# Start-up phase of the adapter and LoRA kernel: activation loads, early hi/lo splits, and evacuation and transposition of the first batch's product

A Trainium2 kernel in raw Bass, reviewed for correctness before it was run.

## The reference

~~~python
import numpy as np
import jax
import jax.numpy as jnp
def _softmax(x, axis=-1):
    return jax.nn.softmax(x, axis=axis)
def _gelu(x):
    return jax.nn.gelu(x, approximate=True)
def _silu(x):
    return jax.nn.silu(x)
def _sigmoid(x):
    return jax.nn.sigmoid(x)
def _layernorm(x, axis=-1, eps=1e-05):
    m = jnp.mean(x, axis=axis, keepdims=True)
    v = jnp.var(x, axis=axis, keepdims=True)
    return (x - m) / jnp.sqrt(v + eps)
def _scatter_add(tgt, idx, src, axis=0):
    return tgt.at[idx].add(src)
def _segment_sum(src, seg, n):
    return jax.ops.segment_sum(src, seg, n)
kernel_name = 'mk_adaln_ffn_d1_seqx_r8_a91e5d'
def setup_inputs(seed: int=0):
    np.random.seed(seed)
    _w = jnp.asarray
    def _rec_inputs():
        import jax
        import jax.numpy as jnp
        _rk = jax.random.key(seed)
        x = -7.109e-05 + 0.9999 * jax.random.normal(jax.random.fold_in(_rk, 1), (8, 128, 512), jnp.float32)
        _lenS = 128 - jax.random.randint(jax.random.fold_in(_rk, 7), (8,), 0, max(1, 128 // 4) + 1, jnp.int32)
        _lenS2 = 128 - jax.random.randint(jax.random.fold_in(_rk, 8), (8,), 0, max(1, 128 // 4) + 1, jnp.int32)
        itok_B_1_14 = jax.random.randint(jax.random.fold_in(_rk, 11), (8,), 1, 15, jnp.int32)
        return (x, itok_B_1_14)
    x, itok_B_1_14 = _rec_inputs()
    def _L0_cond_setup():
        import jax, jax.numpy as jnp
        import numpy as np
        B, S, D_IN = (8, 256, 512)
        A, D_OUT = (16, 512)
        key = jax.random.key(seed)
        k1, k2, k3 = jax.random.split(key, 3)
        x = jax.random.normal(k1, (B, S, D_IN), dtype=jnp.float32)
        weight = jax.random.normal(k2, (A, D_OUT, D_IN), dtype=jnp.float32) * 0.02
        adapter_ids = jax.random.randint(k3, (B,), 0, A, dtype=jnp.int64)
        return {'x': x, 'weight': weight, 'adapter_ids': adapter_ids}
    _L0_cond_all = _L0_cond_setup()
    _L0_cond_in = {k: v for k, v in _L0_cond_all.items() if k in ('weight',)}
    del _L0_cond_all
    def _L0_ffn_setup():
        import jax, jax.numpy as jnp
        import numpy as np
        IMAGE_START_POS = 34
        Q_START = IMAGE_START_POS + 72 + 1
        Q_END = -1
        LORA_ALPHA = 32
        LORA_RANK = 16
        SCALING = LORA_ALPHA / LORA_RANK
        key = jax.random.key(seed)
        ks = jax.random.split(key, 7)
        B_, S, D, O, E, R = (4, 256, 512, 512, 8, LORA_RANK)
        s = 0.02
        return {'x': jax.random.normal(ks[0], (B_, S, D), jnp.float32), 'W': jax.random.normal(ks[1], (O, D), jnp.float32) * s, 'b': jax.random.normal(ks[2], (O,), jnp.float32) * s, 'A': jax.random.normal(ks[3], (E, R, D), jnp.float32) * s, 'B': jax.random.normal(ks[4], (E, O, R), jnp.float32) * s, 'router_W': jax.random.normal(ks[5], (E, D), jnp.float32) * s, 'router_b': jax.random.normal(ks[6], (E,), jnp.float32) * s}
    _L0_ffn_all = _L0_ffn_setup()
    _L0_ffn_in = {k: v for k, v in _L0_ffn_all.items() if k in ('W', 'b', 'A', 'B', 'router_W', 'router_b')}
    del _L0_ffn_all
    return {'x': x, 'itok_B_1_14': itok_B_1_14, 'L0_cond_weight': _L0_cond_in['weight'], 'L0_ffn_W': _L0_ffn_in['W'], 'L0_ffn_b': _L0_ffn_in['b'], 'L0_ffn_A': _L0_ffn_in['A'], 'L0_ffn_B': _L0_ffn_in['B'], 'L0_ffn_router_W': _L0_ffn_in['router_W'], 'L0_ffn_router_b': _L0_ffn_in['router_b']}
def reference(x, itok_B_1_14, L0_cond_weight, L0_ffn_W, L0_ffn_b, L0_ffn_A, L0_ffn_B, L0_ffn_router_W, L0_ffn_router_b):
    import jax
    import jax.numpy as jnp
    def _L0_cond_ref(x, weight, adapter_ids):
        import jax, jax.numpy as jnp
        import numpy as np
        B, S, D_IN = (8, 256, 512)
        A, D_OUT = (16, 512)
        w = weight[adapter_ids]
        return jnp.einsum('bij,bkj->bik', x, w)
    def _L0_ffn_ref(x, W, b, A, B, router_W, router_b):
        import jax, jax.numpy as jnp
        import numpy as np
        IMAGE_START_POS = 34
        Q_START = IMAGE_START_POS + 72 + 1
        Q_END = -1
        LORA_ALPHA = 32
        LORA_RANK = 16
        SCALING = LORA_ALPHA / LORA_RANK
        x_q = x[:, Q_START:Q_END, :]
        q = x_q.mean(axis=1)
        logits = q @ router_W.T + router_b
        routing = jax.nn.softmax(logits, axis=-1)
        base = x @ W.T + b
        t = jnp.einsum('bsd,erd->bser', x, A)
        lora = jnp.einsum('bser,eor,be->bso', t, B, routing) * SCALING
        return base + lora
    x = x + _L0_ffn_ref(_L0_cond_ref(x, L0_cond_weight, itok_B_1_14), L0_ffn_W, L0_ffn_b, L0_ffn_A, L0_ffn_B, L0_ffn_router_W, L0_ffn_router_b)
    return x
_drawn_inputs = setup_inputs
def setup_inputs(seed=0):
    import zlib
    import numpy as np
    out = dict(_drawn_inputs(seed))
    spreads = {}
    factors = {'L0_ffn_b': 2.909,
     'L0_ffn_A': 4.662,
     'L0_ffn_B': 4.658,
     'L0_ffn_router_W': 8.0,
     'L0_ffn_router_b': 8.0}
    for name, (base, spread) in spreads.items():
        noise = np.random.default_rng([zlib.crc32(name.encode()), seed]).standard_normal(out[name].shape)
        drawn = base * np.exp(spread * noise) if base else spread * noise
        out[name] = jnp.asarray(drawn.astype(out[name].dtype))
    for name, factor in factors.items():
        out[name] = (out[name] * factor).astype(out[name].dtype)
    return out
~~~

## The kernel before

This version passed the check below.

~~~python
from contextlib import ExitStack
import concourse.bass as bass
from concourse import mybir
P = 128
F32 = mybir.dt.float32
F32R = mybir.dt.float32r
BF16 = mybir.dt.bfloat16
ALU = mybir.AluOpType
ACT = mybir.ActivationFunctionType
AX = mybir.AxisListType
Q_START, Q_END = 107, 127
LORA_SCALE = 2.0
CONSTS = 44
def adapter_lora_kernel(nc, xT0, xT1, xT, ids, wcT, rest0, rest1, rest2, rest3, out):
    _, _, _, C, S = xT.shape
    ALONE = 2 + xT1.shape[0]
    PAIRS = xT.shape[0] + ALONE // 2
    B = 2 * PAIRS
    D = C * P
    NADAPT = wcT.shape[0]
    E = (CONSTS - C) // (C + 1)
    R = P // E
    FIRST = CONSTS + 2 * D
    SECOND = FIRST + 2 * D
    THIRD = SECOND + 2 * D
    N2 = 2 * S
    RAW = 3
    WARM_UPS = 11
    ON_PE = 4
    EARLY = ((0, 1), (0, 3), (1, 1), (1, 2), (1, 3))
    T = 32
    NT = P // T
    assert S == P and C == 4 and B == 8
    with ExitStack() as ctx:
        def sb(name, shape, dt=F32):
            return ctx.enter_context(nc.sbuf_tensor(name, shape, dt))
        def psum(name):
            return ctx.enter_context(nc.psum_tensor(name, [P, D], F32))
        def sem(name):
            return ctx.enter_context(nc.semaphore(name))
        xT_raw = sb("xT_raw", [P, B, C, S])
        wc_raw = sb("wc_raw", [P, B, C, D])
        rest_raw = sb("rest_raw", [P, THIRD])
        xT_hi = [sb(f"xT_hi{n}", [P, C, S], F32R) for n in range(2)]
        xT_lo = [sb(f"xT_lo{n}", [P, C, S], F32R) for n in range(2)]
        wc_hi = [sb(f"wc_hi{n}", [P, C, D], F32R) for n in range(2)]
        wc_lo = [sb(f"wc_lo{n}", [P, C, D], F32R) for n in range(2)]
        az_hi = sb("az_hi", [P, C + 1, C, P], F32R)
        az_lo = sb("az_lo", [P, C + 1, C, P], F32R)
        b_hi = sb("b_hi", [P, D], F32R)
        b_lo = sb("b_lo", [P, D], F32R)
        ident = sb("ident", [P, P])
        ones = sb("ones", [P, P])
        mask = sb("mask", [P, E])
        warm = sb("warm", [P, D], BF16)
        junk = sb("junk", [P, 1])
        y_sb = sb("y_sb", [P, D])
        y_turn = [sb(f"y_turn{n}", [P, NT, C, T]) for n in range(2)]
        yT_raw = [sb(f"yT_raw{n}", [P, NT, C, T]) for n in range(2)]
        yT_hi = [sb(f"yT_hi{n}", [P, C, 2, S], F32R) for n in range(2)]
        yT_lo = [sb(f"yT_lo{n}", [P, C, 2, S], F32R) for n in range(2)]
        q = sb("q", [P, 2, C])
        prod = sb("prod", [P, 2, C, E])
        part = sb("part", [P, 2, E])
        logit = sb("logit", [P, 2, E])
        nmax = sb("nmax", [P, 2])
        expd = sb("expd", [P, 2, E])
        esum = sb("esum", [P, 2])
        rsum = sb("rsum", [P, 2])
        picked = sb("picked", [P, 2, E])
        rout = sb("rout", [P, 2])
        tsT_hi = sb("tsT_hi", [P, 2, S], F32R)
        tsT_lo = sb("tsT_lo", [P, 2, S], F32R)
        o_sb = sb("o_sb", [P, PAIRS, C, 2, S])
        ps_y = psum("ps_y")
        ps_yT = psum("ps_yT")
        ps_t = psum("ps_t")
        ps_l = psum("ps_l")
        ps_o = [psum(f"ps_o{c}") for c in range(C)]
        rw = rest_raw[:, 0:C * E]
        rbias = rest_raw[:, C * E:C * E + E]
        bias = rest_raw[:, C * E + E:CONSTS]
        az_at = [CONSTS, CONSTS + D, FIRST, SECOND, SECOND + D]
        az_raw = [rest_raw[:, n:n + D] for n in az_at]
        b_raw = rest_raw[:, FIRST + D:SECOND]
        x_half_in = [[sem(f"x{b}_in{n}") for n in range(2)] for b in range(2)]
        x_in = [None] * 2 + [sem(f"x{b}_in") for b in range(2, ALONE)] + [sem(f"x_pair{g}_in") for g in range(ALONE // 2, PAIRS)]
        wc_in = [[sem(f"wc{b}_in{n}") for n in range(2)] for b in range(B)]
        rest_in = [sem(f"rest{n}_in") for n in range(4)]
        stored = [sem(f"stored{g}") for g in range(PAIRS - 1)]
        last_stored = [sem(f"last_stored{c}") for c in range(C)]
        warm_ready = sem("warm_ready")
        ident_zeroed = sem("ident_zeroed")
        ident_ready = sem("ident_ready")
        mask_set = sem("mask_set")
        mask_ready = sem("mask_ready")
        ones_ready = sem("ones_ready")
        az_hi_ready = sem("az_hi_ready")
        az_lo_ready = sem("az_lo_ready")
        b_hi_ready = sem("b_hi_ready")
        b_lo_ready = sem("b_lo_ready")
        xT_hi_ready = sem("xT_hi_ready")
        xT_lo_ready = sem("xT_lo_ready")
        wc_hi_ready = sem("wc_hi_ready")
        wc_lo_ready = sem("wc_lo_ready")
        early_x_hi_ready = sem("early_x_hi_ready")
        early_x_lo_ready = sem("early_x_lo_ready")
        early_wc_hi_ready = sem("early_wc_hi_ready")
        early_wc_lo_ready = sem("early_wc_lo_ready")
        y_done = sem("y_done")
        y_copied = sem("y_copied")
        y_turned = sem("y_turned")
        yT_in = [sem(f"yT{b}_in") for b in range(ON_PE, B)]
        yT_done = sem("yT_done")
        yT_hi_ready = sem("yT_hi_ready")
        yT_lo_ready = sem("yT_lo_ready")
        q_ready = sem("q_ready")
        prod_ready = sem("prod_ready")
        part_ready = sem("part_ready")
        logit_done = sem("logit_done")
        logit_ready = sem("logit_ready")
        nmax_ready = sem("nmax_ready")
        exp_ready = sem("exp_ready")
        rsum_ready = sem("rsum_ready")
        rout_ready = sem("rout_ready")
        t_done = sem("t_done")
        tsT_hi_ready = sem("tsT_hi_ready")
        tsT_lo_ready = sem("tsT_lo_ready")
        o_done = [sem(f"o_done{c}") for c in range(C)]
        o_ready = [sem(f"o_ready{c}") for c in range(C)]
        HALF = C // 2
        def flat(t):
            return t.rearrange("p c s -> p (c s)")
        def per_chunk(t):
            return t.rearrange("p (c s) -> p c s", c=C)
        def half_of(h):
            return slice(HALF * h, HALF * (h + 1))
        def x_arrived(b):
            return x_in[b if b < ALONE else b // 2 + ALONE // 2]
        def y_bank(b):
            return ps_yT if b >= ON_PE and b % 2 else ps_y
        def halves_split(b, h):
            return 2 * (b - RAW) + h + 1
        def move_blocks(queue, b, parts=range(NT)):
            queue.wait_ge(y_turned, b - ON_PE + 1)
            for n in parts:
                queue.dma_start(yT_raw[b % 2][:, n].rearrange("p c s -> p (c s)"),
                                y_turn[b % 2][n * T:(n + 1) * T].rearrange("p k c s -> p k (c s)"))\
                    .then_inc(yT_in[b - ON_PE], 16)
        block = ctx.enter_context(nc.Block())
        @block.sync
        def _(sp):
            _, a = nc.values_load_multi_w_load_instructions(
                ids, engines=[mybir.EngineType.SP], min_val=0, max_val=NADAPT - 1,
                skip_runtime_bounds_check_because="each load of an adapter checks its own address against the table")
            def load_wc(b, h):
                sp.dma_start(wc_raw[:, b, half_of(h), :].rearrange("p c o -> p (c o)"),
                             wcT[bass.ds(a[b], 1), h].rearrange("a p c o -> (a p) (c o)"))\
                    .then_inc(wc_in[b][h], 16)
            def load_x_half(b, h):
                sp.dma_start(flat(xT_raw[:, b, half_of(h), :]), xT0[b, h]).then_inc(x_half_in[b][h], 16)
            def load_x(b):
                sp.dma_start(flat(xT_raw[:, b]), xT1[b - 2]).then_inc(x_arrived(b), 16)
            def load_x_pair(g):
                sp.dma_start(xT_raw[:, 2 * g:2 * g + 2].rearrange("p b c s -> p (b c s)"),
                             xT[g - ALONE // 2].rearrange("p b c s -> p (b c s)")).then_inc(x_arrived(2 * g), 16)
            def load_rest(n, rest, cols):
                sp.dma_start(rest_raw[:, cols], rest).then_inc(rest_in[n], 16)
            load_wc(0, 0)
            load_x_half(0, 1)
            load_wc(0, 1)
            load_x_half(1, 0)
            load_wc(1, 0)
            load_x_half(1, 1)
            load_wc(1, 1)
            load_x(2)
            load_wc(2, 0)
            load_rest(0, rest0, slice(0, CONSTS + D))
            load_wc(2, 1)
            load_x(3)
            load_rest(1, rest1, slice(CONSTS + D, FIRST))
            load_rest(2, rest2, slice(FIRST, SECOND))
            load_rest(3, rest3, slice(SECOND, THIRD))
            load_wc(3, 0)
            load_wc(3, 1)
            for g in range(ALONE // 2, PAIRS):
                load_x_pair(g)
                for b in (2 * g, 2 * g + 1):
                    load_wc(b, 0)
                    load_wc(b, 1)
            def store(g):
                for c in range(C):
                    sp.wait_ge(o_ready[c], g + 1)
                sp.dma_start(out[g], o_sb[:, g].rearrange("p c b s -> p c (b s)")).then_inc(stored[g], 16)
            for g in range(1, PAIRS - 1):
                store(g - 1)
                move_blocks(sp, 2 * g + 2)
                move_blocks(sp, 2 * g + 3, range(NT if g == 1 else HALF))
            store(PAIRS - 2)
            for c in range(C):
                sp.wait_ge(o_ready[c], PAIRS)
                sp.dma_start(out[PAIRS - 1, :, c], o_sb[:, PAIRS - 1, c].rearrange("p b s -> p (b s)"))\
                    .then_inc(last_stored[c], 16)
            for g in range(PAIRS - 1):
                sp.wait_ge(stored[g], 16)
            for c in range(C):
                sp.wait_ge(last_stored[c], 16)
        @block.gpsimd
        def _(pool):
            nc.gpsimd.memset(ident[:], 0.0).then_inc(ident_zeroed, 1)
            nc.gpsimd.memset(mask[:], LORA_SCALE).then_inc(mask_set, 1)
            nc.gpsimd.memset(ones[:], 1.0).then_inc(ones_ready, 1)
            pool.wait_ge(ident_zeroed, 1)
            nc.gpsimd.affine_select(out=ident[:], in_=ident[:], compare_op=ALU.not_equal, fill=1.0, base=0,
                                    pattern=[[-1, P]], channel_multiplier=1).then_inc(ident_ready, 1)
            pool.wait_ge(mask_set, 1)
            nc.gpsimd.affine_select(out=mask[:], in_=mask[:], compare_op=ALU.is_ge, fill=0.0, base=0,
                                    pattern=[[-R, E]], channel_multiplier=1).then_inc(mask_set, 1)
            pool.wait_ge(mask_set, 2)
            nc.gpsimd.affine_select(out=mask[:], in_=mask[:], compare_op=ALU.is_ge, fill=0.0, base=R - 1,
                                    pattern=[[R, E]], channel_multiplier=-1).then_inc(mask_ready, 1)
        @block.scalar
        def _(act):
            copy = nc.scalar.copy
            def hi_az(n):
                act.wait_ge(rest_in[(0, 1, 2, 3, 3)[n]], 16)
                copy(flat(az_hi[:, n]), az_raw[n]).then_inc(az_hi_ready, 1)
            def hi_b():
                act.wait_ge(rest_in[2], 16)
                copy(b_hi[:], b_raw).then_inc(b_hi_ready, 1)
            def copy_y(b, bank):
                act.wait_ge(y_done, b + 1)
                copy(y_sb.rearrange("p (c t k) -> p c t k", c=C, k=NT),
                     bank[:].rearrange("p (c k t) -> p c t k", c=C, k=NT)).then_inc(y_copied, 1)
            def hi_yT(b):
                if b < ON_PE:
                    act.wait_ge(yT_done, b + 1)
                    copy(yT_hi[b // 2 % 2][:, :, b % 2, :], per_chunk(ps_yT[:])).then_inc(yT_hi_ready, 1)
                else:
                    act.wait_ge(yT_in[b - ON_PE], 16 * NT)
                    copy(yT_hi[b // 2 % 2][:, :, b % 2, :].rearrange("p c (n s) -> p c n s", n=NT),
                         yT_raw[b % 2].rearrange("p n c s -> p c n s")).then_inc(yT_hi_ready, 1)
            def hi_x(b):
                act.wait_ge(x_arrived(b), 16)
                copy(flat(xT_hi[b % 2]), flat(xT_raw[:, b])).then_inc(xT_hi_ready, 1)
            def hi_wc(b):
                for h in range(2):
                    act.wait_ge(wc_in[b][h], 16)
                    copy(flat(wc_hi[b % 2][:, half_of(h), :]), flat(wc_raw[:, b, half_of(h), :]))\
                        .then_inc(wc_hi_ready, 1)
            def hi_x_early(b, c):
                act.wait_ge(x_half_in[b][c // HALF], 16)
                copy(xT_hi[b][:, c, :], xT_raw[:, b, c, :]).then_inc(early_x_hi_ready, 1)
            def hi_wc_early(b, c):
                act.wait_ge(wc_in[b][c // HALF], 16)
                copy(wc_hi[b][:, c, :], wc_raw[:, b, c, :]).then_inc(early_wc_hi_ready, 1)
            def exponent(g):
                act.wait_ge(nmax_ready, g + 1)
                for i in range(2):
                    nc.scalar.activation(expd[:, i, :], logit[:, i, :], ACT.Exp, bias=nmax[:, i:i + 1], scale=1.0,
                                         accum_out=esum[:, i:i + 1]).then_inc(exp_ready, 1)
            def hi_tsT(g):
                act.wait_ge(rout_ready, 2 * g + 2)
                act.wait_ge(t_done, g + 1)
                for i in range(2):
                    nc.scalar.activation(tsT_hi[:, i, :], ps_t[:, i * S:(i + 1) * S], ACT.Copy,
                                         scale=rout[:, i:i + 1]).then_inc(tsT_hi_ready, 1)
            act.wait_ge(ident_ready, 1)
            act.dma_start(flat(xT_raw[:, 0, half_of(0), :]), xT0[0, 0]).then_inc(x_half_in[0][0], 16)
            act.wait_ge(warm_ready, 1)
            nc.scalar.activation(junk[:], warm[:, 0:1], ACT.Exp)
            for b, c in EARLY[:3]:
                hi_x_early(b, c)
                hi_wc_early(b, c)
            copy_y(0, ps_y)
            for b, c in EARLY[3:]:
                hi_x_early(b, c)
                hi_wc_early(b, c)
            hi_yT(0)
            copy_y(1, ps_o[3])
            hi_az(0)
            hi_yT(1)
            hi_x(3)
            hi_az(1)
            copy_y(2, ps_y)
            hi_az(2)
            exponent(0)
            hi_b()
            hi_az(3)
            hi_tsT(0)
            hi_yT(2)
            hi_wc(3)
            hi_az(4)
            hi_x(4)
            hi_wc(4)
            copy_y(3, ps_y)
            hi_x(5)
            hi_yT(3)
            hi_wc(5)
            for g in range(1, PAIRS - 1):
                exponent(g)
                hi_tsT(g)
                if g == PAIRS - 2:
                    move_blocks(act, B - 1, range(HALF, NT))
                for b in (2 * g + 4, 2 * g + 5):
                    if b < B:
                        act.wait_ge(y_done, b - 1)
                        hi_x(b)
                        hi_wc(b)
                    hi_yT(b - 2)
            exponent(PAIRS - 1)
            hi_tsT(PAIRS - 1)
        @block.vector
        def _(dve):
            tt = nc.vector.tensor_tensor
            stt = nc.vector.scalar_tensor_tensor
            def lo_az(n):
                dve.wait_ge(az_hi_ready, n + 1)
                tt(flat(az_lo[:, n]), az_raw[n], flat(az_hi[:, n]).bitcast(F32), ALU.subtract)\
                    .then_inc(az_lo_ready, 1)
            def lo_b():
                dve.wait_ge(b_hi_ready, 1)
                tt(b_lo[:], b_raw, b_hi[:].bitcast(F32), ALU.subtract).then_inc(b_lo_ready, 1)
            def lo_x(b):
                dve.wait_ge(xT_hi_ready, b - RAW + 1)
                tt(flat(xT_lo[b % 2]), flat(xT_raw[:, b]), flat(xT_hi[b % 2]).bitcast(F32), ALU.subtract)\
                    .then_inc(xT_lo_ready, 1)
            def lo_wc(b, halves=range(2)):
                for h in halves:
                    part_h = half_of(h)
                    dve.wait_ge(wc_hi_ready, halves_split(b, h))
                    tt(flat(wc_lo[b % 2][:, part_h, :]), flat(wc_raw[:, b, part_h, :]),
                       flat(wc_hi[b % 2][:, part_h, :]).bitcast(F32), ALU.subtract).then_inc(wc_lo_ready, 1)
            def lo_early(n):
                b, c = EARLY[n]
                dve.wait_ge(early_x_hi_ready, n + 1)
                tt(xT_lo[b][:, c, :], xT_raw[:, b, c, :], xT_hi[b][:, c, :].bitcast(F32), ALU.subtract)\
                    .then_inc(early_x_lo_ready, 1)
                dve.wait_ge(early_wc_hi_ready, n + 1)
                tt(wc_lo[b][:, c, :], wc_raw[:, b, c, :], wc_hi[b][:, c, :].bitcast(F32), ALU.subtract)\
                    .then_inc(early_wc_lo_ready, 1)
            def lo_yT(b):
                pair, i = b // 2 % 2, b % 2
                dve.wait_ge(yT_hi_ready, b + 1)
                if b < ON_PE:
                    tt(yT_lo[pair][:, :, i, :], per_chunk(ps_yT[:]), yT_hi[pair][:, :, i, :].bitcast(F32),
                       ALU.subtract).then_inc(yT_lo_ready, 1)
                    nc.vector.tensor_reduce(q[:, i, :], per_chunk(ps_yT[:])[:, :, Q_START:Q_END], AX.X, ALU.add)\
                        .then_inc(q_ready, 1)
                else:
                    tt(yT_lo[pair][:, :, i, :].rearrange("p c (n s) -> p c n s", n=NT),
                       yT_raw[i].rearrange("p n c s -> p c n s"),
                       yT_hi[pair][:, :, i, :].rearrange("p c (n s) -> p c n s", n=NT).bitcast(F32),
                       ALU.subtract).then_inc(yT_lo_ready, 1)
                    nc.vector.tensor_reduce(q[:, i, :], yT_raw[i][:, NT - 1, :, Q_START - S + T:Q_END - S + T], AX.X,
                                            ALU.add).then_inc(q_ready, 1)
            def turn(b):
                dve.wait_ge(y_done, b + 1)
                nc.vector.transpose(y_turn[b % 2].rearrange("p k c s -> p c k s"), y_bank(b)[:].rearrange(
                    "p (c k s) -> p c k s", c=C, k=NT)).then_inc(y_turned, 1)
            def router_parts(g):
                dve.wait_ge(q_ready, 2 * g + 2)
                tt(prod[:].rearrange("p b c e -> p (b c) e"),
                   q[:].rearrange("p b c -> p (b c)").unsqueeze(2).to_broadcast([P, 2 * C, E]),
                   rw.unsqueeze(1).to_broadcast([P, 2, C * E]).rearrange("p b (c e) -> p b c e", c=C), ALU.mult)\
                    .then_inc(prod_ready, 1)
                dve.wait_ge(prod_ready, g + 1)
                nc.vector.tensor_reduce(part[:], prod[:].rearrange("p b c e -> p b e c"), AX.X, ALU.add)\
                    .then_inc(part_ready, 1)
            def logits(g):
                dve.wait_ge(logit_done, g + 1)
                stt(out=logit[:], in0=ps_l[:, 0:2 * E].rearrange("p (b e) -> p b e", b=2),
                    scalar=1.0 / (Q_END - Q_START), in1=rbias.unsqueeze(1).to_broadcast([P, 2, E]), op0=ALU.mult,
                    op1=ALU.add).then_inc(logit_ready, 1)
                dve.wait_ge(logit_ready, g + 1)
                nc.vector.tensor_reduce(nmax[:], logit[:], AX.X, ALU.max, negate=True).then_inc(nmax_ready, 1)
            def routing(g):
                dve.wait_ge(exp_ready, 2 * g + 2)
                nc.vector.reciprocal(rsum[:], esum[:]).then_inc(rsum_ready, 1)
                dve.wait_ge(rsum_ready, g + 1)
                for i in range(2):
                    stt(out=picked[:, i, :], in0=expd[:, i, :], scalar=rsum[:, i:i + 1], in1=mask[:], op0=ALU.mult,
                        op1=ALU.mult, accum_out=rout[:, i:i + 1]).then_inc(rout_ready, 1)
            def lo_tsT(g):
                dve.wait_ge(tsT_hi_ready, 2 * g + 2)
                for i in range(2):
                    stt(out=tsT_lo[:, i, :], in0=ps_t[:, i * S:(i + 1) * S], scalar=rout[:, i:i + 1],
                        in1=tsT_hi[:, i, :].bitcast(F32), op0=ALU.mult, op1=ALU.subtract).then_inc(tsT_lo_ready, 1)
            def finish(g, c):
                dve.wait_ge(o_done[c], g + 1)
                stt(out=o_sb[:, g, c], in0=ps_o[c][:, 0:N2].rearrange("p (b s) -> p b s", b=2),
                    scalar=bias[:, c:c + 1], in1=xT_raw[:, 2 * g:2 * g + 2, c, :], op0=ALU.add, op1=ALU.add)\
                    .then_inc(o_ready[c], 1)
            nc.vector.memset(warm[:], 0.0).then_inc(warm_ready, 1)
            for n in range(len(EARLY)):
                lo_early(n)
            lo_yT(0)
            lo_az(0)
            lo_yT(1)
            dve.wait_ge(rest_in[0], 16)
            router_parts(0)
            lo_x(3)
            lo_az(1)
            logits(0)
            lo_az(2)
            dve.wait_ge(mask_ready, 1)
            routing(0)
            lo_b()
            lo_az(3)
            lo_tsT(0)
            lo_yT(2)
            lo_wc(3)
            lo_az(4)
            for b in range(2):
                for h in range(2):
                    dve.wait_ge(x_half_in[b][h], 16)
            finish(0, 0)
            finish(0, 1)
            lo_x(4)
            lo_wc(4)
            lo_yT(3)
            finish(0, 2)
            lo_x(5)
            finish(0, 3)
            for g in range(1, PAIRS):
                ahead = 2 * g + 2 < B
                router_parts(g)
                if ahead:
                    if g == 1:
                        lo_wc(2 * g + 3, (0,))
                    turn(2 * g + 2)
                    lo_wc(2 * g + 3, (1,))
                logits(g)
                routing(g)
                lo_tsT(g)
                if ahead:
                    turn(2 * g + 3)
                if 2 * g + 4 < B:
                    lo_x(2 * g + 4)
                    lo_wc(2 * g + 4)
                if ahead:
                    lo_yT(2 * g + 2)
                for c in range(3):
                    finish(g, c)
                if 2 * g + 5 == B - 1:
                    lo_wc(2 * g + 5, (0,))
                if ahead:
                    lo_yT(2 * g + 3)
                if 2 * g + 5 == B - 1:
                    lo_x(2 * g + 5)
                if g < PAIRS - 1:
                    finish(g, 3)
            finish(PAIRS - 1, 3)
        @block.tensor
        def _(pe):
            mm = nc.tensor.matmul
            def y_raw(b, c, bank):
                if b < 2 and c % HALF == 0:
                    pe.wait_ge(x_half_in[b][c // HALF], 16)
                elif c == 0:
                    pe.wait_ge(x_arrived(b), 16)
                if c % HALF == 0:
                    pe.wait_ge(wc_in[b][c // HALF], 16)
                last = mm(bank[:], xT_raw[:, b, c, :], wc_raw[:, b, c, :], start=(c == 0), stop=(c == C - 1))
                if c == C - 1:
                    last.then_inc(y_done, 1)
            def y_early(b, c, bank):
                n = EARLY.index((b, c)) + 1
                pe.wait_ge(early_x_lo_ready, n)
                pe.wait_ge(early_wc_hi_ready, n)
                mm(bank[:], xT_hi[b][:, c, :], wc_hi[b][:, c, :], start=False, stop=False)
                mm(bank[:], xT_lo[b][:, c, :], wc_hi[b][:, c, :], start=False, stop=False)
                pe.wait_ge(early_wc_lo_ready, n)
                last = mm(bank[:], xT_hi[b][:, c, :], wc_lo[b][:, c, :], start=False, stop=(c == C - 1))
                if c == C - 1:
                    last.then_inc(y_done, 1)
            def y_split(b, c):
                i = b % 2
                if c == 0:
                    pe.wait_ge(xT_lo_ready, b - RAW + 1)
                if c % HALF == 0:
                    pe.wait_ge(wc_lo_ready, halves_split(b, c // HALF))
                bank = y_bank(b)
                mm(bank[:], xT_hi[i][:, c, :], wc_hi[i][:, c, :], start=(c == 0), stop=False)
                mm(bank[:], xT_hi[i][:, c, :], wc_lo[i][:, c, :], start=False, stop=False)
                last = mm(bank[:], xT_lo[i][:, c, :], wc_hi[i][:, c, :], start=False, stop=(c == C - 1))
                if c == C - 1:
                    last.then_inc(y_done, 1)
            def transpose_y(b):
                pe.wait_ge(y_copied, b + 1)
                if b > 0:
                    pe.wait_ge(q_ready, b)
                for c in range(C):
                    last = nc.tensor.transpose(ps_yT[:, c * S:(c + 1) * S], y_sb[:, c * P:(c + 1) * P], ident[:])
                last.then_inc(yT_done, 1)
            def products(g, n, bank, stop):
                pair = g % 2
                for c in range(C):
                    for k, (stat, mov) in enumerate(((az_hi, yT_hi), (az_lo, yT_hi), (az_hi, yT_lo))):
                        last = mm(bank[:, 0:N2], stat[:, n, c, :], mov[pair][:, c].rearrange("p b s -> p (b s)"),
                                  start=(c == 0 and k == 0), stop=(stop and c == C - 1 and k == 2))
                return last
            def project_t(g):
                pe.wait_ge(yT_lo_ready, 2 * g + 2)
                products(g, 0, ps_t, True).then_inc(t_done, 1)
            def base(g, c):
                if g > 0:
                    pe.wait_ge(o_ready[c], g)
                products(g, c + 1, ps_o[c], False)
            def lora(g, c):
                pe.wait_ge(tsT_lo_ready, 2 * g + 2)
                cols = slice(c * P, (c + 1) * P)
                for k, (stat, mov) in enumerate(((b_hi, tsT_hi), (b_lo, tsT_hi), (b_hi, tsT_lo))):
                    last = mm(ps_o[c][:, 0:N2], stat[:, cols], mov[:].rearrange("p b s -> p (b s)"), start=False,
                              stop=(k == 2))
                last.then_inc(o_done[c], 1)
            def logits(g):
                pe.wait_ge(part_ready, g + 1)
                mm(ps_l[:, 0:2 * E], ones[:], part[:].rearrange("p b e -> p (b e)"), start=True, stop=True)\
                    .then_inc(logit_done, 1)
            pe.wait_ge(warm_ready, 1)
            for _ in range(WARM_UPS):
                mm(ps_l[:], warm[:, 0:P], warm[:], start=True, stop=True)
            y_raw(0, 0, ps_y)
            y_early(0, 1, ps_y)
            y_raw(0, 2, ps_y)
            y_early(0, 3, ps_y)
            y_raw(1, 0, ps_o[3])
            y_early(1, 1, ps_o[3])
            pe.wait_ge(ident_ready, 1)
            transpose_y(0)
            y_early(1, 2, ps_o[3])
            y_early(1, 3, ps_o[3])
            for c in range(C):
                y_raw(2, c, ps_y)
                if c == 0:
                    transpose_y(1)
            pe.wait_ge(ones_ready, 1)
            logits(0)
            pe.wait_ge(az_lo_ready, 1)
            project_t(0)
            pe.wait_ge(az_lo_ready, 2)
            base(0, 0)
            transpose_y(2)
            pe.wait_ge(az_lo_ready, 3)
            base(0, 1)
            pe.wait_ge(b_lo_ready, 1)
            lora(0, 0)
            lora(0, 1)
            pe.wait_ge(az_lo_ready, 4)
            base(0, 2)
            lora(0, 2)
            for c in range(C):
                y_split(3, c)
            pe.wait_ge(az_lo_ready, 5)
            base(0, 3)
            transpose_y(3)
            lora(0, 3)
            for c in range(C):
                y_split(4, c)
            project_t(1)
            logits(1)
            base(1, 0)
            pe.wait_ge(q_ready, 4)
            for c in range(C):
                y_split(5, c)
            base(1, 1)
            lora(1, 0)
            lora(1, 1)
            for c in range(2, C):
                base(1, c)
                lora(1, c)
            pe.wait_ge(y_turned, 1)
            for c in range(C):
                y_split(6, c)
            project_t(2)
            logits(2)
            pe.wait_ge(y_turned, 2)
            for c in range(C):
                y_split(7, c)
            base(2, 0)
            base(2, 1)
            lora(2, 0)
            lora(2, 1)
            for c in range(2, C):
                base(2, c)
                lora(2, c)
            g = PAIRS - 1
            project_t(g)
            logits(g)
            for c in range(3):
                base(g, c)
            for c in range(3):
                lora(g, c)
            base(g, 3)
            lora(g, 3)
def kernel(x, itok_B_1_14, L0_cond_weight, L0_ffn_W, L0_ffn_b, L0_ffn_A, L0_ffn_B, L0_ffn_router_W,
           L0_ffn_router_b):
    import numpy as np
    import concourse.bacc as bacc
    from concourse.bass_utils import run_bass_kernel_spmd
    x, wc, w, bias, a, b, rw, rb = (np.asarray(v) for v in (
        x, L0_cond_weight, L0_ffn_W, L0_ffn_b, L0_ffn_A, L0_ffn_B, L0_ffn_router_W, L0_ffn_router_b))
    nb, s, d = x.shape
    c = d // P
    e, r, _ = a.shape
    def contraction_first(m):
        m = np.moveaxis(m.reshape(*m.shape[:-1], c, P), (-1, -2), (-3, -2))
        return np.ascontiguousarray(m)
    def turned(m):
        axis = m.ndim - 3
        m = m.reshape(*m.shape[:axis], 4, 32, *m.shape[axis + 1:])
        return np.ascontiguousarray(np.swapaxes(m, axis, axis + 1)).reshape(*m.shape[:axis], P, *m.shape[axis + 2:])
    az = np.concatenate([a.reshape(e * r, d), w]).reshape(c + 1, P, d)
    consts = np.concatenate([turned(contraction_first(rw)).reshape(P, c * e), np.broadcast_to(rb.reshape(1, e), (P, e)),
                             bias.reshape(c, P).T], axis=1)
    xT = contraction_first(x).reshape(nb, P, c, s)
    azT = turned(contraction_first(az)).reshape(c + 1, P, d)
    bT = b.transpose(0, 2, 1).reshape(e * r, d)
    wcT = contraction_first(wc).reshape(-1, P, 2, c // 2, d).transpose(0, 2, 1, 3, 4)
    arrays = {
        "xT0": np.ascontiguousarray(xT[:2].reshape(2, P, 2, c // 2 * s).transpose(0, 2, 1, 3)),
        "xT1": xT[2:4].reshape(2, P, c * s),
        "xT": np.ascontiguousarray(xT[4:].reshape(-1, 2, P, c, s).transpose(0, 2, 1, 3, 4)),
        "ids": np.ascontiguousarray(np.asarray(itok_B_1_14).reshape(1, nb)),
        "wcT": np.ascontiguousarray(wcT),
        "rest0": np.concatenate([consts, azT[0]], axis=1),
        "rest1": azT[1],
        "rest2": np.concatenate([azT[2], bT], axis=1),
        "rest3": np.concatenate([azT[3], azT[4]], axis=1),
    }
    nc = bacc.Bacc("TRN2", target_bir_lowering=False, num_devices=1)
    args = [nc.dram_tensor(f"in_{n}_dram", v.shape, mybir.dt.from_np(v.dtype), kind="ExternalInput").ap()
            for n, v in arrays.items()]
    out = nc.dram_tensor("out_0_dram", (nb // 2, P, c, 2 * s), F32, kind="ExternalOutput").ap()
    adapter_lora_kernel(nc, *args, out)
    got = run_bass_kernel_spmd(nc, [{f"in_{n}_dram": v for n, v in arrays.items()}], core_ids=[0])
    outT = got.results[0]["out_0_dram"].reshape(nb // 2, P, c, 2, s)
    return np.ascontiguousarray(outT.transpose(0, 3, 4, 2, 1).reshape(nb, s, d))
~~~

## The change

The change shortens the path to the first transposed product. Activations of the first four batches now arrive as one DMA each. The early float32r splits cover the odd chunks of batches 0 and 1 plus one chunk of batch 2, and one strided instruction splits both odd x chunks of a batch. Batch 0's product leaves PSUM in two halves, the first through ScalarE and the second through VectorE, so that TensorE can start transposing sooner. TensorE transposes batch 0 before it begins batch 1.

~~~diff
--- before.py
+++ after.py
@@ -10,11 +10,11 @@
 AX = mybir.AxisListType
 Q_START, Q_END = 107, 127
 LORA_SCALE = 2.0
 CONSTS = 44
-def adapter_lora_kernel(nc, xT0, xT1, xT, ids, wcT, rest0, rest1, rest2, rest3, out):
+def adapter_lora_kernel(nc, xT0, xT, ids, wcT, rest0, rest1, rest2, rest3, out):
     _, _, _, C, S = xT.shape
-    ALONE = 2 + xT1.shape[0]
+    ALONE = xT0.shape[0]
     PAIRS = xT.shape[0] + ALONE // 2
     B = 2 * PAIRS
     D = C * P
     NADAPT = wcT.shape[0]
@@ -26,9 +26,9 @@
     N2 = 2 * S
     RAW = 3
     WARM_UPS = 11
     ON_PE = 4
-    EARLY = ((0, 1), (0, 3), (1, 1), (1, 2), (1, 3))
+    EARLY = ((0, 1), (0, 3), (1, 1), (1, 3), (2, 1))
     T = 32
     NT = P // T
     assert S == P and C == 4 and B == 8
     with ExitStack() as ctx:
@@ -82,10 +82,9 @@
         bias = rest_raw[:, C * E + E:CONSTS]
         az_at = [CONSTS, CONSTS + D, FIRST, SECOND, SECOND + D]
         az_raw = [rest_raw[:, n:n + D] for n in az_at]
         b_raw = rest_raw[:, FIRST + D:SECOND]
-        x_half_in = [[sem(f"x{b}_in{n}") for n in range(2)] for b in range(2)]
-        x_in = [None] * 2 + [sem(f"x{b}_in") for b in range(2, ALONE)] + [sem(f"x_pair{g}_in") for g in range(ALONE // 2, PAIRS)]
+        x_in = [sem(f"x{b}_in") for b in range(ALONE)] + [sem(f"x_pair{g}_in") for g in range(ALONE // 2, PAIRS)]
         wc_in = [[sem(f"wc{b}_in{n}") for n in range(2)] for b in range(B)]
         rest_in = [sem(f"rest{n}_in") for n in range(4)]
         stored = [sem(f"stored{g}") for g in range(PAIRS - 1)]
         last_stored = [sem(f"last_stored{c}") for c in range(C)]
@@ -108,8 +107,9 @@
         early_wc_hi_ready = sem("early_wc_hi_ready")
         early_wc_lo_ready = sem("early_wc_lo_ready")
         y_done = sem("y_done")
         y_copied = sem("y_copied")
+        y0_end_copied = sem("y0_end_copied")
         y_turned = sem("y_turned")
         yT_in = [sem(f"yT{b}_in") for b in range(ON_PE, B)]
         yT_done = sem("yT_done")
         yT_hi_ready = sem("yT_hi_ready")
@@ -140,8 +140,12 @@
         def y_bank(b):
             return ps_yT if b >= ON_PE and b % 2 else ps_y
         def halves_split(b, h):
             return 2 * (b - RAW) + h + 1
+        def y_columns(t):
+            return t.rearrange("p (c t k) -> p c t k", c=C, k=NT)
+        def y_turns(bank):
+            return bank[:].rearrange("p (c k t) -> p c t k", c=C, k=NT)
         def move_blocks(queue, b, parts=range(NT)):
             queue.wait_ge(y_turned, b - ON_PE + 1)
             for n in parts:
                 queue.dma_start(yT_raw[b % 2][:, n].rearrange("p c s -> p (c s)"),
@@ -156,23 +160,19 @@
             def load_wc(b, h):
                 sp.dma_start(wc_raw[:, b, half_of(h), :].rearrange("p c o -> p (c o)"),
                              wcT[bass.ds(a[b], 1), h].rearrange("a p c o -> (a p) (c o)"))\
                     .then_inc(wc_in[b][h], 16)
-            def load_x_half(b, h):
-                sp.dma_start(flat(xT_raw[:, b, half_of(h), :]), xT0[b, h]).then_inc(x_half_in[b][h], 16)
             def load_x(b):
-                sp.dma_start(flat(xT_raw[:, b]), xT1[b - 2]).then_inc(x_arrived(b), 16)
+                sp.dma_start(flat(xT_raw[:, b]), xT0[b]).then_inc(x_arrived(b), 16)
             def load_x_pair(g):
                 sp.dma_start(xT_raw[:, 2 * g:2 * g + 2].rearrange("p b c s -> p (b c s)"),
                              xT[g - ALONE // 2].rearrange("p b c s -> p (b c s)")).then_inc(x_arrived(2 * g), 16)
             def load_rest(n, rest, cols):
                 sp.dma_start(rest_raw[:, cols], rest).then_inc(rest_in[n], 16)
             load_wc(0, 0)
-            load_x_half(0, 1)
             load_wc(0, 1)
-            load_x_half(1, 0)
+            load_x(1)
             load_wc(1, 0)
-            load_x_half(1, 1)
             load_wc(1, 1)
             load_x(2)
             load_wc(2, 0)
             load_rest(0, rest0, slice(0, CONSTS + D))
@@ -227,12 +227,11 @@
                 copy(flat(az_hi[:, n]), az_raw[n]).then_inc(az_hi_ready, 1)
             def hi_b():
                 act.wait_ge(rest_in[2], 16)
                 copy(b_hi[:], b_raw).then_inc(b_hi_ready, 1)
-            def copy_y(b, bank):
+            def copy_y(b, bank, chunks=slice(0, C)):
                 act.wait_ge(y_done, b + 1)
-                copy(y_sb.rearrange("p (c t k) -> p c t k", c=C, k=NT),
-                     bank[:].rearrange("p (c k t) -> p c t k", c=C, k=NT)).then_inc(y_copied, 1)
+                copy(y_columns(y_sb)[:, chunks], y_turns(bank)[:, chunks]).then_inc(y_copied, 1)
             def hi_yT(b):
                 if b < ON_PE:
                     act.wait_ge(yT_done, b + 1)
                     copy(yT_hi[b // 2 % 2][:, :, b % 2, :], per_chunk(ps_yT[:])).then_inc(yT_hi_ready, 1)
@@ -247,14 +246,14 @@
                 for h in range(2):
                     act.wait_ge(wc_in[b][h], 16)
                     copy(flat(wc_hi[b % 2][:, half_of(h), :]), flat(wc_raw[:, b, half_of(h), :]))\
                         .then_inc(wc_hi_ready, 1)
-            def hi_x_early(b, c):
-                act.wait_ge(x_half_in[b][c // HALF], 16)
-                copy(xT_hi[b][:, c, :], xT_raw[:, b, c, :]).then_inc(early_x_hi_ready, 1)
+            def hi_x_early(b):
+                act.wait_ge(x_arrived(b), 16)
+                copy(xT_hi[b % 2][:, 1::2, :], xT_raw[:, b, 1::2, :]).then_inc(early_x_hi_ready, 1)
             def hi_wc_early(b, c):
                 act.wait_ge(wc_in[b][c // HALF], 16)
-                copy(wc_hi[b][:, c, :], wc_raw[:, b, c, :]).then_inc(early_wc_hi_ready, 1)
+                copy(wc_hi[b % 2][:, c, :], wc_raw[:, b, c, :]).then_inc(early_wc_hi_ready, 1)
             def exponent(g):
                 act.wait_ge(nmax_ready, g + 1)
                 for i in range(2):
                     nc.scalar.activation(expd[:, i, :], logit[:, i, :], ACT.Exp, bias=nmax[:, i:i + 1], scale=1.0,
@@ -265,20 +264,22 @@
                 for i in range(2):
                     nc.scalar.activation(tsT_hi[:, i, :], ps_t[:, i * S:(i + 1) * S], ACT.Copy,
                                          scale=rout[:, i:i + 1]).then_inc(tsT_hi_ready, 1)
             act.wait_ge(ident_ready, 1)
-            act.dma_start(flat(xT_raw[:, 0, half_of(0), :]), xT0[0, 0]).then_inc(x_half_in[0][0], 16)
+            act.dma_start(flat(xT_raw[:, 0]), xT0[0]).then_inc(x_arrived(0), 16)
             act.wait_ge(warm_ready, 1)
             nc.scalar.activation(junk[:], warm[:, 0:1], ACT.Exp)
-            for b, c in EARLY[:3]:
-                hi_x_early(b, c)
-                hi_wc_early(b, c)
-            copy_y(0, ps_y)
-            for b, c in EARLY[3:]:
-                hi_x_early(b, c)
-                hi_wc_early(b, c)
+            hi_x_early(0)
+            hi_wc_early(0, 1)
+            hi_wc_early(0, 3)
+            hi_x_early(1)
+            copy_y(0, ps_y, half_of(0))
+            hi_wc_early(1, 1)
             hi_yT(0)
+            hi_wc_early(1, 3)
+            hi_x_early(2)
             copy_y(1, ps_o[3])
+            hi_wc_early(2, 1)
             hi_az(0)
             hi_yT(1)
             hi_x(3)
             hi_az(1)
@@ -330,16 +331,20 @@
                     part_h = half_of(h)
                     dve.wait_ge(wc_hi_ready, halves_split(b, h))
                     tt(flat(wc_lo[b % 2][:, part_h, :]), flat(wc_raw[:, b, part_h, :]),
                        flat(wc_hi[b % 2][:, part_h, :]).bitcast(F32), ALU.subtract).then_inc(wc_lo_ready, 1)
-            def lo_early(n):
-                b, c = EARLY[n]
-                dve.wait_ge(early_x_hi_ready, n + 1)
-                tt(xT_lo[b][:, c, :], xT_raw[:, b, c, :], xT_hi[b][:, c, :].bitcast(F32), ALU.subtract)\
-                    .then_inc(early_x_lo_ready, 1)
-                dve.wait_ge(early_wc_hi_ready, n + 1)
-                tt(wc_lo[b][:, c, :], wc_raw[:, b, c, :], wc_hi[b][:, c, :].bitcast(F32), ALU.subtract)\
+            def lo_x_early(b):
+                dve.wait_ge(early_x_hi_ready, b + 1)
+                tt(xT_lo[b % 2][:, 1::2, :], xT_raw[:, b, 1::2, :], xT_hi[b % 2][:, 1::2, :].bitcast(F32),
+                   ALU.subtract).then_inc(early_x_lo_ready, 1)
+            def lo_wc_early(b, c):
+                dve.wait_ge(early_wc_hi_ready, EARLY.index((b, c)) + 1)
+                tt(wc_lo[b % 2][:, c, :], wc_raw[:, b, c, :], wc_hi[b % 2][:, c, :].bitcast(F32), ALU.subtract)\
                     .then_inc(early_wc_lo_ready, 1)
+            def copy_y0_end():
+                dve.wait_ge(y_done, 1)
+                nc.vector.tensor_copy(y_columns(y_sb)[:, half_of(1)], y_turns(ps_y)[:, half_of(1)])\
+                    .then_inc(y0_end_copied, 1)
             def lo_yT(b):
                 pair, i = b // 2 % 2, b % 2
                 dve.wait_ge(yT_hi_ready, b + 1)
                 if b < ON_PE:
@@ -391,11 +396,18 @@
                 stt(out=o_sb[:, g, c], in0=ps_o[c][:, 0:N2].rearrange("p (b s) -> p b s", b=2),
                     scalar=bias[:, c:c + 1], in1=xT_raw[:, 2 * g:2 * g + 2, c, :], op0=ALU.add, op1=ALU.add)\
                     .then_inc(o_ready[c], 1)
             nc.vector.memset(warm[:], 0.0).then_inc(warm_ready, 1)
-            for n in range(len(EARLY)):
-                lo_early(n)
+            lo_x_early(0)
+            lo_wc_early(0, 1)
+            lo_wc_early(0, 3)
+            copy_y0_end()
+            lo_x_early(1)
+            lo_wc_early(1, 1)
             lo_yT(0)
+            lo_wc_early(1, 3)
+            lo_x_early(2)
+            lo_wc_early(2, 1)
             lo_az(0)
             lo_yT(1)
             dve.wait_ge(rest_in[0], 16)
             router_parts(0)
@@ -411,10 +423,9 @@
             lo_yT(2)
             lo_wc(3)
             lo_az(4)
             for b in range(2):
-                for h in range(2):
-                    dve.wait_ge(x_half_in[b][h], 16)
+                dve.wait_ge(x_arrived(b), 16)
             finish(0, 0)
             finish(0, 1)
             lo_x(4)
             lo_wc(4)
@@ -445,34 +456,32 @@
                 if 2 * g + 5 == B - 1:
                     lo_wc(2 * g + 5, (0,))
                 if ahead:
                     lo_yT(2 * g + 3)
-                if 2 * g + 5 == B - 1:
+                if 2 * g + 4 < B:
                     lo_x(2 * g + 5)
                 if g < PAIRS - 1:
                     finish(g, 3)
             finish(PAIRS - 1, 3)
         @block.tensor
         def _(pe):
             mm = nc.tensor.matmul
             def y_raw(b, c, bank):
-                if b < 2 and c % HALF == 0:
-                    pe.wait_ge(x_half_in[b][c // HALF], 16)
-                elif c == 0:
+                if c == 0:
                     pe.wait_ge(x_arrived(b), 16)
                 if c % HALF == 0:
                     pe.wait_ge(wc_in[b][c // HALF], 16)
                 last = mm(bank[:], xT_raw[:, b, c, :], wc_raw[:, b, c, :], start=(c == 0), stop=(c == C - 1))
                 if c == C - 1:
                     last.then_inc(y_done, 1)
             def y_early(b, c, bank):
-                n = EARLY.index((b, c)) + 1
-                pe.wait_ge(early_x_lo_ready, n)
+                i, n = b % 2, EARLY.index((b, c)) + 1
+                pe.wait_ge(early_x_lo_ready, b + 1)
                 pe.wait_ge(early_wc_hi_ready, n)
-                mm(bank[:], xT_hi[b][:, c, :], wc_hi[b][:, c, :], start=False, stop=False)
-                mm(bank[:], xT_lo[b][:, c, :], wc_hi[b][:, c, :], start=False, stop=False)
+                mm(bank[:], xT_hi[i][:, c, :], wc_hi[i][:, c, :], start=False, stop=False)
+                mm(bank[:], xT_lo[i][:, c, :], wc_hi[i][:, c, :], start=False, stop=False)
                 pe.wait_ge(early_wc_lo_ready, n)
-                last = mm(bank[:], xT_hi[b][:, c, :], wc_lo[b][:, c, :], start=False, stop=(c == C - 1))
+                last = mm(bank[:], xT_hi[i][:, c, :], wc_lo[i][:, c, :], start=False, stop=(c == C - 1))
                 if c == C - 1:
                     last.then_inc(y_done, 1)
             def y_split(b, c):
                 i = b % 2
@@ -490,8 +499,10 @@
                 pe.wait_ge(y_copied, b + 1)
                 if b > 0:
                     pe.wait_ge(q_ready, b)
                 for c in range(C):
+                    if b == 0 and c == HALF:
+                        pe.wait_ge(y0_end_copied, 1)
                     last = nc.tensor.transpose(ps_yT[:, c * S:(c + 1) * S], y_sb[:, c * P:(c + 1) * P], ident[:])
                 last.then_inc(yT_done, 1)
             def products(g, n, bank, stop):
                 pair = g % 2
@@ -524,18 +535,19 @@
             y_raw(0, 0, ps_y)
             y_early(0, 1, ps_y)
             y_raw(0, 2, ps_y)
             y_early(0, 3, ps_y)
+            pe.wait_ge(ident_ready, 1)
+            transpose_y(0)
             y_raw(1, 0, ps_o[3])
             y_early(1, 1, ps_o[3])
-            pe.wait_ge(ident_ready, 1)
-            transpose_y(0)
-            y_early(1, 2, ps_o[3])
+            y_raw(1, 2, ps_o[3])
             y_early(1, 3, ps_o[3])
-            for c in range(C):
-                y_raw(2, c, ps_y)
-                if c == 0:
-                    transpose_y(1)
+            y_raw(2, 0, ps_y)
+            transpose_y(1)
+            y_early(2, 1, ps_y)
+            y_raw(2, 2, ps_y)
+            y_raw(2, 3, ps_y)
             pe.wait_ge(ones_ready, 1)
             logits(0)
             pe.wait_ge(az_lo_ready, 1)
             project_t(0)
@@ -618,10 +630,9 @@
     azT = turned(contraction_first(az)).reshape(c + 1, P, d)
     bT = b.transpose(0, 2, 1).reshape(e * r, d)
     wcT = contraction_first(wc).reshape(-1, P, 2, c // 2, d).transpose(0, 2, 1, 3, 4)
     arrays = {
-        "xT0": np.ascontiguousarray(xT[:2].reshape(2, P, 2, c // 2 * s).transpose(0, 2, 1, 3)),
-        "xT1": xT[2:4].reshape(2, P, c * s),
+        "xT0": xT[:4].reshape(4, P, c * s),
         "xT": np.ascontiguousarray(xT[4:].reshape(-1, 2, P, c, s).transpose(0, 2, 1, 3, 4)),
         "ids": np.ascontiguousarray(np.asarray(itok_B_1_14).reshape(1, nb)),
         "wcT": np.ascontiguousarray(wcT),
         "rest0": np.concatenate([consts, azT[0]], axis=1),
~~~

## The check

The check is the build for the chip, then a run in the instruction-level simulator with its race detector on. The run must end, and the outputs must be finite and agree with the reference within bounds. The ways it can end:

A. it passes
B. a data race: two accesses to the same memory (SBUF, PSUM or DRAM) that nothing orders, a PSUM bank conflict among them
C. a semaphore race: a wait that different increments can meet, or an increment or clear that is not ordered with a wait and can change what the wait sees
D. deadlock or hang: instructions wait on each other for ever, whether the build finds the cycle, the simulator stops, or the run times out
E. NaN or inf turns up in an output or on the way
F. wrong values: finite, but they differ from the reference by more than the check allows
G. a read of memory that was never written or still holds another tile's data, or an access out of bounds
H. the build refuses the kernel: no space, an operand or instruction that the hardware rules do not allow, or a check of the builder such as low-precision accumulation
I. the chip stops the program with an error

## The review, before the run

**Loads.** `ALONE = xT0.shape[0]` is 4 and `PAIRS` is 4, so `x_in` holds six semaphores. `x_arrived(b)` gives 0..3 for single batches, then 4 and 5 for pairs. `load_x(1)`, `load_x(2)`, `load_x(3)` and the ACT DMA for batch 0 cover all four. The host array `xT[:4].reshape(4, P, c * s)` matches `flat(xT_raw[:, b])`. `finish(0, …)` still follows waits on x0 and x1. Safe.

**Early semaphores.** ACT raises `early_x_hi_ready` three times in order 0, 1, 2, and DVE waits for `b + 1`; PE waits for `b + 1` on `early_x_lo_ready`, which DVE raises in the same order. The five `early_wc_*` increments follow `EARLY` on both ACT and DVE. Each semaphore has one incrementing engine, and the DVE half copy has its own `y0_end_copied`. No semaphore race is visible.

**Buffer reuse for batch 2.** `hi_x_early(2)` and `hi_wc_early(2, 1)` overwrite slot 0, which batch 0 used. ACT passed `y_done >= 1` in `copy_y(0, …)`. DVE passed it in `copy_y0_end` before `lo_x_early(2)`. That increment comes from the last matmul of `y_early(0, 3)`, which already waited for DVE's splits. `hi_x(4)` and `hi_wc(4)` come after `copy_y(2, ps_y)`, which waits for `y_done >= 3`. `hi_x(3)` and `hi_wc(3)` come after `copy_y(1, ps_o[3])`. Safe.

**Deadlock.** `y_done` 1 needs only splits that precede `copy_y0_end` on DVE and `copy_y(0, …)` on ACT. `transpose_y(0)` needs those two copies, and `hi_yT(0)` and `lo_yT(0)` follow it. `y_done` 2 needs `lo_wc_early(1, 3)`, fed by ACT before `copy_y(1, …)`. `y_early(2, 1)` needs `early_wc_lo_ready` 5, which comes after `copy_y(1, …)`; PE already waits for that copy in `transpose_y(1)`. No cycle.

**y_sb.** ACT writes columns 0..255 and DVE 256..511. PE waits for `y_copied` before chunk 0 and for `y0_end_copied` at `c == HALF`. `copy_y(1, …)` follows `hi_yT(0)`, hence `yT_done`. Safe.

**Accumulation and tail.** `start` is true only at chunk 0 of each product and `y_done` rises once per batch. `y_raw(2, 0, ps_y)` comes after both evacuations. The condition `if 2 * g + 4 < B` around `lo_x(2 * g + 5)` is true only at g = 1, as the old test was.

**ps_y, the place that deserves the least trust.** `copy_y(0, ps_y, half_of(0))` on ACT waits only for `y_done >= 1`. `copy_y0_end()` on DVE waits for the same value and reads `y_turns(ps_y)[:, half_of(1)]`. Neither engine waits for the other, and the only join is later, on PE.

`ps_y` is `[P, 512]` fp32, which is 2 KiB per partition and exactly one bank. Both reads span all 128 partitions, so all four quadrants are shared. The disjoint columns 0..255 and 256..511 do not separate them. The Trainium skill's PSUM page states that two engines on one bank and quadrant collide, with ScalarE read against VectorE read and disjoint columns both included.

By the cycle table on the skill's VectorE page, the reads last about (172 + 256) / 1.2 = 357 ns and (120 + 256) / 0.96 = 392 ns. Both are released by the same increment, unless ACT is still held in `hi_x_early(1)` for x1. That possible delay is not an ordering.

The old code never did this. `lo_yT` waits for `yT_hi_ready` before DVE reads `ps_yT`, and `lo_tsT` waits for both `tsT_hi_ready` increments before reading `ps_t`. A fix would chain the two copies, or put the halves of batch 0's product in two banks.

**Remaining doubts.** The check may flag only pairs that include a write, in which case the kernel passes. `1::2` on a dimension of four must yield chunks 1 and 3; a builder that refuses or rounds it differently would fail elsewhere. Numerics are neutral: batch 1 chunk 2 becomes plain fp32 and batch 2 chunk 1 becomes a three-product split.

Chances: A 0.30, B 0.60, C 0.01, D 0.02, E 0.01, F 0.01, G 0.01, H 0.03, I 0.01.

Forecast: B.

## The result

The version failed with a data race.

~~~text
PsumBankConflict: PSUM bank conflict (core 0): Activation READ(ps_y) and the earlier DVE READ(ps_y) both use PSUM bank 0, partitions 0-31, and nothing orders them: the earlier instruction is DVE instruction #5 and engine Activation is only synchronized with DVE instructions through #4. Two engines may not access one 2048-byte PSUM bank within the same 32-partition quadrant at the same time, reads included and whether or not their bytes overlap (here partitions 0-127 on DVE and 0-127 on Activation): the bank is one single-ported RAM per partition and the hardware does not arbitrate. On trn2 the NEFF runs to completion and NRT reports TRAINIUM_NC_ERROR_TYPE_PSUM_COLLISION (NRT_EXEC_COMPLETED_WITH_ERR, code 1004), a colliding read can return corrupted data and a colliding Activation or DVE write is mostly dropped; measured for every pairing of a PE write, an Activation read or write and a DVE read or write in one block, clean across quadrants and across banks. Order the two with a semaphore wait, or put them on different banks. (neuron-cc's scheduler fences such pairs, in a pass concourse does not run; Tile serializes the accesses to each PSUM bank.)
Prior Instruction I-352 : DVE TensorCopy wait:S[y_done]>=1 out=[dt.float32@y_sb_set+256:[[512, 128], [1, 256]]] in=[dt.float32@ps_y_set+256:[[512, 128], [128, 2], [1, 32], [32, 4]]]  update:S[y0_end_copied]++1
Current Instruction I-236 : ACT TensorCopy wait:S[y_done]>=1 out=[dt.float32@y_sb_set:[[512, 128], [1, 256]]] in=[dt.float32@ps_y_set:[[512, 128], [128, 2], [1, 32], [32, 4]]]  update:S[y_copied]++1
~~~

## The repair

A later version passed the same check. Against the failing version:

~~~diff
--- before.py
+++ after.py
@@ -108,7 +108,7 @@
         early_wc_lo_ready = sem("early_wc_lo_ready")
         y_done = sem("y_done")
         y_copied = sem("y_copied")
-        y0_end_copied = sem("y0_end_copied")
+        y0_half_copied = sem("y0_half_copied")
         y_turned = sem("y_turned")
         yT_in = [sem(f"yT{b}_in") for b in range(ON_PE, B)]
         yT_done = sem("yT_done")
@@ -228,9 +228,9 @@
             def hi_b():
                 act.wait_ge(rest_in[2], 16)
                 copy(b_hi[:], b_raw).then_inc(b_hi_ready, 1)
-            def copy_y(b, bank, chunks=slice(0, C)):
+            def copy_y(b, bank, chunks=slice(0, C), signal=y_copied):
                 act.wait_ge(y_done, b + 1)
-                copy(y_columns(y_sb)[:, chunks], y_turns(bank)[:, chunks]).then_inc(y_copied, 1)
+                copy(y_columns(y_sb)[:, chunks], y_turns(bank)[:, chunks]).then_inc(signal, 1)
             def hi_yT(b):
                 if b < ON_PE:
                     act.wait_ge(yT_done, b + 1)
@@ -272,7 +272,8 @@
             hi_wc_early(0, 1)
             hi_wc_early(0, 3)
             hi_x_early(1)
-            copy_y(0, ps_y, half_of(0))
+            copy_y(0, ps_y, half_of(0), y0_half_copied)
+            copy_y(0, ps_y, half_of(1))
             hi_wc_early(1, 1)
             hi_yT(0)
             hi_wc_early(1, 3)
@@ -340,10 +341,6 @@
                 dve.wait_ge(early_wc_hi_ready, EARLY.index((b, c)) + 1)
                 tt(wc_lo[b % 2][:, c, :], wc_raw[:, b, c, :], wc_hi[b % 2][:, c, :].bitcast(F32), ALU.subtract)\
                     .then_inc(early_wc_lo_ready, 1)
-            def copy_y0_end():
-                dve.wait_ge(y_done, 1)
-                nc.vector.tensor_copy(y_columns(y_sb)[:, half_of(1)], y_turns(ps_y)[:, half_of(1)])\
-                    .then_inc(y0_end_copied, 1)
             def lo_yT(b):
                 pair, i = b // 2 % 2, b % 2
                 dve.wait_ge(yT_hi_ready, b + 1)
@@ -400,7 +397,6 @@
             lo_x_early(0)
             lo_wc_early(0, 1)
             lo_wc_early(0, 3)
-            copy_y0_end()
             lo_x_early(1)
             lo_wc_early(1, 1)
             lo_yT(0)
@@ -496,12 +492,14 @@
                 if c == C - 1:
                     last.then_inc(y_done, 1)
             def transpose_y(b):
-                pe.wait_ge(y_copied, b + 1)
-                if b > 0:
+                if b == 0:
+                    pe.wait_ge(y0_half_copied, 1)
+                else:
+                    pe.wait_ge(y_copied, b + 1)
                     pe.wait_ge(q_ready, b)
                 for c in range(C):
                     if b == 0 and c == HALF:
-                        pe.wait_ge(y0_end_copied, 1)
+                        pe.wait_ge(y_copied, 1)
                     last = nc.tensor.transpose(ps_yT[:, c * S:(c + 1) * S], y_sb[:, c * P:(c + 1) * P], ident[:])
                 last.then_inc(yT_done, 1)
             def products(g, n, bank, stop):
~~~

## Which parts matter

Each of these was run through the same check:

- only the part of the repair at lines 231 to 233 (from `def copy_y(b, bank, chunks=slice(0, C)):`) of the failing version: failed with a data race, as before
- only the part of the repair at lines 403 to 403 (from `copy_y0_end()`) of the failing version: deadlocked ("DeadlockException: Deadlock detected! / simulate(): machine quiescent with 29 timeline(s) still parked — deadlock: /   core 0 I-1047: parked on SemWait { wait: SyncWait { sync_type: semaphore, id: 96, ant_name: Some("barrier_Pool_Activation_PE_DVE_SP_gather"), wait_mode: sem_ge_imm, wait_value: Some(4), wait_reg: None }, receive_overhead_ns: 8 }")
- the repair without its part at lines 275 to 275 (from `copy_y(0, ps_y, half_of(0))`) of the failing version: deadlocked ("DeadlockException: Deadlock detected! / simulate(): machine quiescent with 33 timeline(s) still parked — deadlock: /   core 0 I-1047: parked on SemWait { wait: SyncWait { sync_type: semaphore, id: 96, ant_name: Some("barrier_Pool_Activation_PE_DVE_SP_gather"), wait_mode: sem_ge_imm, wait_value: Some(4), wait_reg: None }, receive_overhead_ns: 8 }")

## Why

**The fault.** Two engines read one PSUM bank and nothing puts one read before the other. ACT runs `copy_y(0, ps_y, half_of(0))`, whose only wait is `act.wait_ge(y_done, b + 1)`, that is `y_done >= 1`. DVE runs `copy_y0_end()`, whose only wait is `dve.wait_ge(y_done, 1)` before it reads `y_turns(ps_y)[:, half_of(1)]`.

`ps_y` is `[P, D]` in F32 with D = 512. That is 2048 bytes per partition, one whole bank, and both reads cover partitions 0-127. The columns are disjoint, ACT from column 0 and DVE from column 256. The rule goes by bank and quadrant, not by bytes.

**How the message comes about.** DVE's instructions up to the copy are the `warm` memset, `lo_x_early(0)`, `lo_wc_early(0, 1)`, `lo_wc_early(0, 3)` and the copy. Counted from one, the copy is number 5, which fits the message.

Beyond the `warm` memset, for which ACT waits directly, ACT's knowledge of DVE comes through PE. `y_early(0, 3)` waits for `early_wc_lo_ready` 2, the increment of `lo_wc_early(0, 3)`, number 4. Its last matmul then raises `y_done`. So ACT's wait orders it after DVE's number 4 and says nothing of number 5. The two copies are joined only later, on PE, by `y_copied` and `y0_end_copied`.

The version before the change had one reader of batch 0's product in this bank: ACT copied all four chunks.

**What the repair does.** It takes the second half away from DVE. ACT now runs both half copies in its own order, so no cross-engine pair of reads of batch 0's product in `ps_y` is left. PE's next write to that bank, `y_raw(2, 0, ps_y)`, comes after `transpose_y(0)`, which waits for `y_copied` 1 at `c == HALF`, now raised by the second half. This is a cure and does not merely silence the check. The parallel read is given up, but PE can still start transposing after the first half.

**What the runs of parts decide.**

- The `signal` parameter alone (lines 231 to 233) leaves the race. Its default is `y_copied`, so nothing changes.
- Removing only the call `copy_y0_end()` (line 403) gives a deadlock instead of the conflict. By the code, PE parks inside `transpose_y(0)` at `pe.wait_ge(y0_end_copied, 1)`, whose only increment stood in the uncalled function. ACT then parks in the later `hi_yT(0)` on `yT_done`, and DVE in `lo_yT(0)` on `yT_hi_ready`.
- The repair without its part at line 275 also deadlocks. By the code, PE parks at the top of `transpose_y(0)` on `y0_half_copied`, which no line then raises.

So removing the call removes the race. The pair of ACT copies and the waits in `transpose_y` replace the work and the signals. Renaming the semaphore and deleting the function's definition have no part in the race. The repair leaves the loads, the strided splits, the batch 2 split and the PE order as they were, so none of these fails the check.

**A smaller repair, not run.** Adding `dve.wait_ge(y_copied, 1)` to `copy_y0_end` would put DVE's read after ACT's. ACT raises that value without needing anything later from DVE, so no cycle appears in the code.

**Not settled.** The deadlock text shown names only a barrier wait, so the parked lines above are read from the code. How far the two reads overlap in time was not shown.

## On a chip

Yes, whenever the two reads overlap: the tool message and the Trainium skill's PSUM page both say the hardware does not arbitrate, the run completes with error 1004, and a colliding read can return wrong data, which here would put wrong values of batch 0's product into `y_sb`. The page reports ScalarE read against VectorE read on one bank and quadrant as measured, disjoint columns included; this kernel itself was not run on a chip.

## The review in hindsight

The review forecast B and named the exact pair. The deciding step was to ask of two half copies not only which columns they touch but which bank. It computed that `[P, 512]` fp32 is one bank, saw that both sides wait on the same `y_done >= 1`, and stated "Neither engine waits for the other, and the only join is later, on PE."

It also set the new pair against the kernel's older habit, where `lo_yT` and `lo_tsT` make DVE wait for ACT's read of the same bank. That comparison shows the missing wait without any timing argument. It rightly refused to count a possible delay of ACT in `hi_x_early(1)` as an ordering.

The 0.30 left on a pass rested on the checker possibly ignoring pairs of reads. The message says "reads included", so that doubt is now closed. Of the parts it marked safe, the loads were left unchanged by the repair, which passed. The repair rewrote the `y_sb` copies and their waits, and with `copy_y0_end` it removed the wait that the review cited for DVE's reuse of slot 0; `lo_x_early(2)` still follows `lo_yT(0)`.

## What to carry to other kernels

When the evacuation of a PSUM tile is split between ScalarE and VectorE, check banks and 32-partition quadrants, not columns: two unordered reads by different engines of disjoint columns in one bank and quadrant still conflict. Two waits on the same producer's semaphore order each reader after the producer and by themselves leave the readers unordered with each other. To separate that pair of reads, chain the readers with a semaphore, keep both halves on one engine, or place the halves in different banks; every other access to those banks still needs its own check. When one of the copies is then moved or removed, follow its semaphore to every wait, since dropping only the call here turned the race into a deadlock.
